# A change to a kernel

A Trainium2 kernel in raw Bass. Each change is traced through the code before it is run; then its result is given, and at the end why.

## The inputs

From the reference program:

~~~python
kernel_name = 'mk_seq_postln_d1_jaxref_r8_516b1a'
~~~

The reference program's inputs, by name, type and shape:

~~~text
L0_attn_X: float32 [8, 512, 128]
L0_attn_W_in: float32 [644, 128]
L0_attn_conv_w: float32 [384, 4]
L0_attn_conv_b: float32 [384]
L0_attn_dt_bias: float32 [4]
L0_attn_A_log: float32 [4]
L0_attn_D: float32 [4]
L0_attn_norm_w: float32 [256]
L0_attn_W_out: float32 [128, 256]
L0_ffn_w_qkv: float32 [128, 384]
L0_ffn_w_o: float32 [128, 128]
L0_ffn_g1: float32 [128]
L0_ffn_b1: float32 [128]
L0_ffn_wg: float32 [128, 8]
L0_ffn_w1: float32 [8, 128, 512]
L0_ffn_bb1: float32 [8, 512]
L0_ffn_w2: float32 [8, 512, 128]
L0_ffn_bb2: float32 [8, 128]
L0_ffn_g2: float32 [128]
L0_ffn_b2: float32 [128]
~~~

## The kernel

This version passes the check below. Parts that the changes do not touch are left out, as marked.

~~~python
import numpy as np
import concourse.bass as bass
from concourse import mybir
from contextlib import ExitStack
F32 = mybir.dt.float32
BF16 = mybir.dt.bfloat16
U32 = mybir.dt.uint32
ALU = mybir.AluOpType
ACT = mybir.ActivationFunctionType
AX = mybir.AxisListType
P = 128
BATCH, SEQ, D = 8, 512, 128
TILES = SEQ // P
EPS = 1e-5
DI, NS, MH, HD, TAPS = 256, 64, 4, 64, 4
# ... lines 16 to 19 left out
AH, DH = 16, 8
PARTS = 3
# ... lines 22 to 25 left out
SCALE = (DH ** -0.5, 1.0)
class Row:
    def __init__(self, it, p):
        self.it, self.p = it, p
    def __call__(self, per, k):
        return self.it * (2 * per) + (self.p * per + k)
# ... lines 32 to 47 left out
        self.row, self.n = row, 0
# ... lines 49 to 74 left out
        self.first = -(-nc.sbuf_base // 32) * 32
# ... lines 76 to 107 left out
def mamba_layer(nc, X, W_in, conv_w, conv_b, dt_bias, A_log, Dskip, norm_w, W_out, b2, w_qkv, x1_dram, x1b_dram, qk_parts, v_dram, qk):
    sems = []
    with ExitStack() as ctx:
# ... lines 111 to 128 left out
        ident = sb("ident", [P, P])
        ones = sb("ones", [P, P])
        upto = sb("upto", [P, P])
        after = sb("after", [P, P])
# ... lines 133 to 136 left out
        xT = sb("xT", [P, SEQ])
# ... lines 138 to 169 left out
        x1 = [sb(f"x1o{p}", [P, TILES, D]) for p in range(2)]
# ... lines 171 to 173 left out
        wqk = sb("wqk", [P, 2, DH, AH])
        x1T = sb("x1T", [P, SEQ])
        part = [[sb(f"part{n}{p}", [P, PARTS, SEQ], BF16) for p in range(2)] for n in range(2)]
        rest = [sb(f"rest{n}", [P, SEQ]) for n in range(2)]
        v = [sb(f"v_a{p}", [P, TILES, D]) for p in range(2)]
        ps = ctx.enter_context(nc.psum_tensor("psA", [P, 8, 512], F32))
        def bank(k, n=1):
            return ps[:, k:k + n, :].rearrange("p k n -> p (k n)")
        w_in_sem, proj_loaded = sem("weights_loaded"), sem("projections_loaded")
        consts = sem("constants_made")
        setup_ps = sem("setup_transposed")
        setup_sb = sem("setup_copied")
        x_in = [sem(f"x_loaded{k}") for k in range(XBUF)]
        x1_used = [sem(f"x1_stored{p}") for p in range(2)]
        b2_loaded, x1b_ready, x1b_used = sem("b2_loaded"), sem("x1b_ready"), [sem(f"x1b_stored{p}") for p in range(2)]
        xT_ps, xT_sb, conv_ps, dt_ps, z_ps = sem("xT_ps"), sem("xT_sb"), sem("conv_ps"), sem("dt_ps"), sem("z_ps")
        tap0, conv_done, silu = sem("tap0"), sem("conv_done"), sem("silu")
        c_moved, u_ready, ln_ready, a_ready = [sem(f"c_moved{p}") for p in range(2)], sem("u_ready"), sem("ln_ready"), sem("a_ready")
        xtr_ps, bctr_ps, btok_ready = sem("xtr_ps"), sem("bctr_ps"), sem("btok_ready")
        xdt_ready, dx_ready = sem("xdt_ready"), sem("dx_ready")
        cs_ps, ecs_ready = sem("cs_ps"), sem("ecs_ready")
        ra_ready, seg_ps, decay_ready, m_ready, xw_ready = sem("ra_ready"), sem("seg_ps"), sem("decay_ready"), sem("m_ready"), sem("xw_ready")
        g_ps, hn_ps, h_ready = sem("g_ps"), sem("hn_ps"), sem("h_ready")
        intra_ps, intra_read, inter_ps = sem("intra_ps"), sem("intra_read"), sem("inter_ps")
        y_ready, ss_ready, rstd_ready = sem("y_ready"), sem("ss_ready"), sem("rstd_ready")
        yT_ps, yT_sb, o_ps = sem("yT_ps"), sem("yT_sb"), sem("o_ps")
        r_ready, var_ready, rstd2_ready, x1_ready = sem("r_ready"), sem("var_ready"), sem("rstd2_ready"), sem("x1_ready")
        front_own, scan_own, tail_own, act_own, pool_own = sem("front_own"), sem("scan_own"), sem("tail_own"), sem("act_own"), sem("pool_own")
        wqkv_loaded, w_ordered = sem("wqkv_loaded"), sem("wqk_ordered")
        x1T_ps, x1T_sb, qk_ps, v_ps, v_sb = sem("x1T_ps"), sem("x1T_sb"), sem("qk_ps"), sem("v_ps"), sem("v_sb")
        first_part, rest_ready, second_part, third_part = sem("first_part"), sem("rest_ready"), sem("second_part"), sem("third_part")
        stored = [sem(f"qkv_stored{p}") for p in range(2)]
        sp_passed, pool_passed, dve_passed = sem("sp_passed_a"), sem("pool_passed_a"), sem("dve_passed_a")
        block = ctx.enter_context(nc.Block())
        x_rows = X.rearrange("b (t p) d -> b p t d", p=P)
        x1_rows = x1_dram.rearrange("b (t p) d -> b p t d", p=P)
        x1b_rows = x1b_dram.rearrange("b (t p) d -> b p t d", p=P)
# ... lines 211 to 216 stand in the diff
                pe.wait_ge(decay_ready, row(4, c - 1))
            nc.tensor.matmul(bank(4 + c % 2), after[:, :], ra[c % 2][:, :, :].rearrange("p h n -> p (h n)"),
                             start=True, stop=False)
            nc.tensor.matmul(bank(4 + c % 2).rearrange("p (h n) -> p h n", n=P), hide[:, :],
                             ident16[:, :].unsqueeze(1).broadcast_to([P, MH, P]), start=False, stop=True).then_inc(seg_ps, 1)
        def intra(pe, row, c):
# ... lines 223 to 234 stand in the diff
            ins.then_inc(intra_ps, 1)
        def first_scores(pe, *units):
            for u in units:
                if u % (NMAX // GROUPS) == 0:
# ... lines 239 to 244 stand in the diff
                qk.scores(u, 0, bank(FIRST_BANK[u]))
        def first_maxima(dve, *units):
            for u in units:
                dve.wait_ge(qk.s_ps, u + 1)
                qk.largest(u, bank(FIRST_BANK[u]))
        def turn_x1(pe, b):
            pe.wait_ge(x1_ready, b + 1)
# ... lines 252 to 276 stand in the diff
        def _(sp):
            sp.dma_start(win[:, :, :], W_in[0:PROJ - MH, :].rearrange("(c p) d -> p c d", p=P)).then_inc(proj_loaded, 16)
            sp.dma_start(win_dt[:, :], W_in[PROJ - MH:PROJ, :]).then_inc(proj_loaded, 16)
            sp.dma_start(wout[:, :], W_out).then_inc(proj_loaded, 16)
            sp.dma_start(xin[0][:, :, :], x_rows[0]).then_inc(x_in[0], 16)
            sp.dma_start(nw[:, :], norm_w.rearrange("(k p) -> p k", p=P), allow_slow_non_contiguous=True).then_inc(w_in_sem, 16)
            sp.dma_start(cw[:, :, :], conv_w.rearrange("(c p) k -> p c k", p=P)).then_inc(w_in_sem, 16)
            sp.dma_start(cb[:, :], conv_b.rearrange("(c p) -> p c", p=P), allow_slow_non_contiguous=True).then_inc(w_in_sem, 16)
            sp.dma_start(dtb[:, :], over_partitions(dt_bias)).then_inc(w_in_sem, 16)
            sp.dma_start(a_log[:, :], over_partitions(A_log)).then_inc(w_in_sem, 16)
            sp.dma_start(dskip[:, :], over_partitions(Dskip)).then_inc(w_in_sem, 16)
            sp.dma_start(xin[1][:, :, :], x_rows[1]).then_inc(x_in[1], 16)
            sp.dma_start(b2b[:, :], over_partitions(b2)).then_inc(b2_loaded, 16)
            sp.dma_start(wqkv[:, :], w_qkv).then_inc(wqkv_loaded, 16)
            sp.wait_ge(consts, 12)
            for q in range(2):
                sp.dma_start(qk.k[q][QK_ROWS:MAX_ROWS, :, :], kones[:, :].unsqueeze(1).broadcast_to([PARTS, AH, SEQ])).then_inc(qk.kones_loaded, 16)
            def store_qkv(b):
                for n in range(2):
                    sp.wait_ge(third_part, 2 * b + n + 1)
                    sp.dma_start(qk_parts[n][b].rearrange("s c n -> c s n"), part[n][b % 2][:, :, :]).then_inc(stored[b % 2], 16)
                sp.wait_ge(v_sb, b + 1)
                sp.dma_start(v_rows[b], v[b % 2][:, :, :]).then_inc(stored[b % 2], 16)
            def load_qk(b):
                sp.wait_ge(stored[b % 2], 48)
                for g in range(GROUPS):
                    for s in range(PARTS):
                        qk.load_q(sp, qk_parts[0], b, g, s)
                        qk.load_k(sp, qk_parts[1], b, g, s)
# ... lines 306 to 308 left out
            def move_c(it, p):
                row, q = Row(it, p), p % 2
                wait_apart(sp, silu, row(3, 2), sp_passed)
# ... lines 312 to 316 left out
            def body(it, p, first, load, last):
# ... lines 318 to 323 left out
                if not first:
                    sp.wait_ge(x1_ready, before(1, 1))
                    sp.dma_start(x1_rows[it * 2 + p - 1], x1[(p - 1) % 2][:, :, :]).then_inc(x1_used[(p - 1) % 2], 16)
# ... lines 327 to 342 left out
            sp.dma_start(x1_rows[BATCH - 1], x1[1][:, :, :]).then_inc(x1_used[1], 16)
# ... lines 344 to 352 left out
        def _(pool):
            nc.gpsimd.memset(ones[:, :], 1.0).then_inc(consts, 1)
            pool.wait_ge(consts, 1)
            nc.gpsimd.affine_select(out=ident[:, :], in_=ones[:, :], compare_op=ALU.is_equal, fill=0.0, base=0,
# ... lines 357 to 382 left out
            def xw_step(row, c):
# ... lines 384 to 386 left out
                pool.wait_ge(decay_ready, row(4, c + 1))
# ... lines 388 to 406 left out
            def shift(b):
# ... lines 408 to 412 left out
                nc.gpsimd.tensor_tensor(x1b[b % 2][:, :, :], x1[b % 2][:, :, :], b2b[:, :].unsqueeze(1).broadcast_to([P, TILES, D]),
                                        ALU.add).then_inc(x1b_ready, 1)
            def split(b, n):
                pool.wait_ge(rest_ready, 2 * b + n + 1)
                nc.gpsimd.tensor_copy(part[n][b % 2][:, 1, :], rest[n][:, :]).then_inc(second_part, 1)
                pool.wait_ge(second_part, 2 * b + n + 1)
                nc.gpsimd.tensor_tensor(part[n][b % 2][:, 2, :], rest[n][:, :], part[n][b % 2][:, 1, :],
                                        ALU.subtract).then_inc(third_part, 1)
            def body(it, p, first, last):
                row, before, next_row = Row(it, p), Row(it, p - 1), Row(it, p + 1)
# ... lines 423 to 436 left out
                if not last:
                    ra_step(next_row, 0)
# ... lines 439 to 447 left out
        def _(act):
            act.wait_ge(w_in_sem, 16 * 6)
            nc.scalar.activation(a_neg[:, :], a_log[:, :], ACT.Exp).then_inc(setup_sb, 1)
            def xT_copy(b):
                act.wait_ge(xT_ps, b + 1)
                if b:
                    act.wait_ge(z_ps, b)
                nc.scalar.activation(xT[:, :], bank(x_bank(b)), ACT.Copy).then_inc(xT_sb, 1)
            def newest_tap(row, c):
                act.wait_ge(conv_ps, row(3, c + 1))
                act.wait_ge(silu, row(3, 0))
                nc.scalar.activation(acc[:, c, :], bank(6 + c % 2), ACT.Identity, bias=cb[:, c:c + 1],
                                     scale=cw[:, c, TAPS - 1:TAPS]).then_inc(tap0, 1)
            def softplus_exp(row):
                act.wait_ge(u_ready, row(3, 2))
                nc.scalar.activation(eu[:, :, :], absu[:, :, :], ACT.Exp, scale=-1.0).then_inc(ln_ready, 1)
            def softplus_ln(row):
                act.wait_ge(u_ready, row(3, 3))
                nc.scalar.activation(lnu[:, :, :], one_e[:, :, :], ACT.Ln).then_inc(ln_ready, 1)
            def silus(it, p):
                row, before, q = Row(it, p), Row(it, p - 1), p % 2
                old = not (isinstance(it, int) and it * 2 + p < 2)
                act.wait_ge(conv_done, row(3, 2))
                if old:
                    act.wait_ge(intra_ps, before(4, 0))
                nc.scalar.activation(xc[q][:, :, :], acc[:, 0:2, :], ACT.Silu).then_inc(silu, 1)
                act.wait_ge(conv_done, row(3, 3))
                if old:
                    act.wait_ge(c_moved[q], (it + p // 2) * 16)
                    act.wait_ge(bctr_ps, before(1, 0))
                    act.wait_ge(g_ps, before(1, 0))
                nc.scalar.activation(bc[q][:, :], acc[:, 2, :], ACT.Silu).then_inc(silu, 1)
                act.wait_ge(z_ps, row(1, 1))
                if old:
                    act.wait_ge(y_ready, before(1, 0))
                nc.scalar.activation(zs[q][:, :, :].rearrange("p t n -> p (t n)"), bank(6, 2), ACT.Silu).then_inc(silu, 1)
            def cumulative(row):
                act.wait_ge(cs_ps, row(1, 1))
                act.wait_ge(y_ready, row(1, 0))
                nc.scalar.activation(ecs[:, :, :].rearrange("p t h -> p (t h)"), bank(3)[:, 16:32], ACT.Exp).then_inc(act_own, 1)
                nc.scalar.activation(etot[:, :, :].rearrange("p t h -> p (t h)"), bank(3)[0:NS, 32:48], ACT.Exp).then_inc(ecs_ready, 1)
            def decays(row, c):
                act.wait_ge(seg_ps, row(4, c + 1))
                used = row(4, c - 1)
                if not (isinstance(used, int) and used <= 0):
                    act.wait_ge(m_ready, used)
                    act.wait_ge(xw_ready, row(3, max(c - 1, 0)))
                nc.scalar.activation(decay[c % 2][:, :, :].rearrange("p h n -> p (h n)"), bank(4 + c % 2),
                                     ACT.Exp).then_inc(decay_ready, 1)
            def b_copy(row):
                act.wait_ge(bctr_ps, row(1, 1))
                act.wait_ge(hn_ps, row(3, 0))
                nc.scalar.activation(btok[:, :, :], bank(2).rearrange("p (t n) -> p t n", t=TILES)[:, :, 0:NS],
                                     ACT.Copy).then_inc(btok_ready, 1)
            def squares(row, half):
                act.wait_ge(y_ready, row(1, 1))
                act.wait_ge(rstd_ready, row(1, 0))
                for t in range(2 * half, 2 * half + 2):
                    if t >= 1:
                        act.wait_ge(ss_ready, row(4, t))
                    nc.scalar.activation(sq[:, :], y[:, t, :], ACT.Square, accum_out=ss[:, t:t + 1]).then_inc(ss_ready, 1)
            def yT_copy(row):
                act.wait_ge(yT_ps, row(1, 1))
                act.wait_ge(o_ps, row(1, 0))
                nc.scalar.activation(yT[:, :, :].rearrange("p k n -> p (k n)"), bank(4, 2), ACT.Copy).then_inc(yT_sb, 1)
            def x1T_copy(b):
# ... lines 514 to 529 stand in the diff
                newest_tap(start, c)
            softplus_exp(start)
            newest_tap(start, 2)
            softplus_ln(start)
            silus(0, 0)
# ... lines 535 to 562 stand in the diff
                    silus(it, p + 1)
                if it * 2 + p + 2 < BATCH:
                    xT_copy(it * 2 + p + 2)
            all_rows(act, body)
            squares(Row(BATCH // 2 - 1, 1), 0)
# ... lines 568 to 574 stand in the diff
        def _(dve):
            dve.wait_ge(setup_ps, 1)
            nc.vector.tensor_copy(winT[:, :], bank(0, 2)[:, 0:PROJ]).then_inc(setup_sb, 1)
            dve.wait_ge(w_in_sem, 16 * 6)
            for k in range(2):
                nc.vector.tensor_scalar(woutT[:, k, :], bank(2)[:, k * P:(k + 1) * P], nw[:, k:k + 1], 0.5,
                                        ALU.mult, ALU.mult).then_inc(setup_sb, 1)
            dve.wait_ge(consts, 8)
            dve.wait_ge(setup_sb, 4)
# ... lines 584 to 595 stand in the diff
            def taps(row, c):
                dve.wait_ge(tap0, row(3, c + 1))
                for k in range(TAPS - 1):
                    s = TAPS - 1 - k
                    if k:
                        front.wait()
                    ins = nc.vector.scalar_tensor_tensor(out=acc[:, c, s:SEQ], in0=bank(6 + c % 2)[:, 0:SEQ - s],
                                                         scalar=cw[:, c, k:k + 1], in1=acc[:, c, s:SEQ],
                                                         op0=ALU.mult, op1=ALU.add)
                    if k < TAPS - 2:
                        front.add(ins)
                    else:
                        ins.then_inc(conv_done, 1)
            def steps_e(row):
                dve.wait_ge(ln_ready, row(2, 1))
                nc.vector.tensor_scalar(one_e[:, :, :], eu[:, :, :], 1.0, None, ALU.add).then_inc(u_ready, 1)
            def steps_dt(row):
                dve.wait_ge(u_ready, row(3, 3))
                front.add(nc.vector.tensor_scalar(den[:, :, :], one_e[:, :, :], -1.0, 1e-30, ALU.add, ALU.max))
                front.wait()
                front.add(nc.vector.reciprocal(den[:, :, :], den[:, :, :]))
                front.wait()
                dve.wait_ge(ln_ready, row(2, 2))
                front.add(nc.vector.tensor_tensor(lnu[:, :, :], lnu[:, :, :], den[:, :, :], ALU.mult))
                front.wait()
                front.add(nc.vector.tensor_scalar(den[:, :, :], one_e[:, :, :], 1.0, None, ALU.is_equal))
                front.wait()
                front.add(nc.vector.tensor_tensor(lnu[:, :, :], lnu[:, :, :], den[:, :, :], ALU.add))
                front.wait()
                front.add(nc.vector.tensor_tensor(lnu[:, :, :], lnu[:, :, :], eu[:, :, :], ALU.mult))
# ... lines 626 to 636 left out
            def x_by_token(row):
# ... lines 638 to 646 left out
                nc.vector.tensor_tensor(dx[:, :, :].rearrange("p t (h d) -> p t h d", h=MH), bank(0, 2).rearrange("p (t h d) -> p t h d", t=TILES, h=MH),
                                        dskip[:, :].unsqueeze(1).unsqueeze(3).broadcast_to([P, TILES, MH, HD]),
                                        ALU.mult).then_inc(dx_ready, 1)
            def masked(row, c):
                dve.wait_ge(g_ps, row(1, 1))
                dve.wait_ge(decay_ready, row(4, c + 1))
# ... lines 653 to 656 left out
            def states(row):
# ... lines 658 to 662 left out
                nc.vector.tensor_copy(hs[0:NS, 1, :], bank(2)[0:NS, 0:DI]).then_inc(h_ready, 1)
                for c in range(1, TILES - 1):
                    dve.wait_ge(h_ready, row(3, c))
# ... lines 666 to 670 left out
                    nc.vector.tensor_tensor(hs[0:NS, c + 1, :], hs[0:NS, c + 1, :], src, ALU.add).then_inc(h_ready, 1)
            def y_steps(row, p):
# ... lines 673 to 675 left out
                nc.vector.tensor_tensor(y[:, :, :].rearrange("p t n -> p (t n)"), bank(0, 2),
                                        dx[:, :, :].rearrange("p t n -> p (t n)"), ALU.add).then_inc(intra_read, 1)
# ... lines 678 to 683 left out
                dve.wait_ge(intra_read, row(1, 1))
                scan.add(nc.vector.tensor_tensor(y[:, 1:TILES, :], y[:, 1:TILES, :], t1[:, 1:TILES, :], ALU.add))
                scan.wait()
                dve.wait_ge(silu, row(3, 3))
# ... lines 688 to 699 left out
                    if t == TILES - 1:
                        ins.then_inc(r_ready, 1)
                    else:
                        tail.add(ins)
                tail.wait()
                dve.wait_ge(r_ready, row(1, 1))
                for t in range(TILES):
                    ins = nc.vector.bn_stats(bst[:, t, :], r[:, t, :])
                tail.add(ins)
                dve.wait_ge(rstd2_ready, row(1, 0))
                tail.wait_apart(dve_passed)
                for t in range(TILES):
                    ins = nc.vector.bn_aggr(mv[:, t, :], bst[:, t, :])
                ins.then_inc(var_ready, 1)
                tail.end()
            def normalise(row, it, p):
                dve.wait_ge(var_ready, row(1, 1))
                dve.wait_ge(rstd2_ready, row(1, 1))
                dve.wait_ge(x1_used[p % 2], (it + p // 2) * 16)
                if it * 2 + p >= 2:
                    dve.wait_ge(x1b_ready, it * 2 + p - 1)
                    dve.wait_ge(x1T_ps, it * 2 + p - 1)
                for t in range(TILES):
                    ins = nc.vector.scalar_tensor_tensor(out=x1[p % 2][:, t, :], in0=r[:, t, :], scalar=mv[:, t, 0:1],
                                                         in1=rstd2[:, t:t + 1].broadcast_to([P, D]),
                                                         op0=ALU.subtract, op1=ALU.mult)
                ins.then_inc(x1_ready, 1)
            def rests(b):
                for n in range(2):
# ... lines 729 to 741 stand in the diff
            taps(start, 2)
            steps_dt(start)
# ... lines 744 to 754 stand in the diff
                if not last:
                    steps_e(next_row)
                if not last:
# ... lines 758 to 765 stand in the diff
                if not last:
                    taps(next_row, 1)
                masked(row, 3)
                if last:
                    first_maxima(dve, 4)
                states(row)
                if not last:
                    taps(next_row, 2)
                y_steps(row, p)
                if not last:
                    steps_dt(next_row)
            all_rows(dve, body)
            end = Row(BATCH // 2 - 1, 1)
            first_maxima(dve, *range(5, 11))
            residual(end, BATCH - 1)
            rests(BATCH - 2)
            first_maxima(dve, 11, 12, 13)
            normalise(end, BATCH // 2 - 1, 1)
            first_maxima(dve, *range(14, 20))
            rests(BATCH - 1)
            first_maxima(dve, *range(20, FIRST_UNITS))
        @block.tensor
        def _(pe):
            pe.wait_ge(proj_loaded, 16 * 3)
            pe.wait_ge(consts, 2)
            for c in range(PROJ // P):
                nc.tensor.transpose(bank(0, 2)[:, c * P:(c + 1) * P], win[:, c, :], ident[:, :])
            nc.tensor.transpose(bank(1)[:, P:P + MH], win_dt[:, :], ident[0:MH, 0:MH])
            for k in range(2):
                ins = nc.tensor.transpose(bank(2)[:, k * P:(k + 1) * P], wout[:, k * P:(k + 1) * P], ident[:, :])
            ins.then_inc(setup_ps, 1)
            def turn_x(b):
                pe.wait_ge(x_in[b % XBUF], 16 * (b // XBUF + 1))
                if b == 1:
                    pe.wait_ge(setup_sb, 5)
                if b >= 2:
                    pe.wait_ge(h_ready, 3 * (b - 1))
                for t in range(TILES):
# ... lines 804 to 820 stand in the diff
                pe.wait_ge(conv_done, row(3, 3))
                for t in range(TILES):
                    ins = nc.tensor.matmul(bank(6, 2)[:, t * DI:(t + 1) * DI], xT[:, t * P:(t + 1) * P],
                                           winT[:, 0:DI], start=True, stop=True)
                ins.then_inc(z_ps, 1)
            def turn_xc(row, p):
                pe.wait_ge(silu, row(3, 1))
                pe.wait_ge(intra_read, row(1, 0))
                for t in range(TILES):
                    for k in range(2):
                        ins = nc.tensor.transpose(bank(0, 2)[:, t * DI + k * P:t * DI + (k + 1) * P],
                                                  xc[p % 2][:, k, t * P:(t + 1) * P], ident[:, :])
                ins.then_inc(xtr_ps, 1)
# ... lines 834 to 845 stand in the diff
                for t in range(TILES):
                    ins = nc.tensor.matmul(bank(3)[:, t * P:(t + 1) * P], bc[q][:, t * P:(t + 1) * P],
                                           cz[q][:, t * P:(t + 1) * P], start=True, stop=True)
                ins.then_inc(g_ps, 1)
            def turn_bc(row, p):
                pe.wait_ge(r_ready, row(1, 0))
                for t in range(TILES):
                    ins = nc.tensor.transpose(bank(2)[:, t * P:(t + 1) * P], bc[p % 2][:, t * P:(t + 1) * P], ident[:, :])
                ins.then_inc(bctr_ps, 1)
            def state(row, c):
                pe.wait_ge(btok_ready, row(1, 1))
                pe.wait_ge(xw_ready, row(3, c + 1))
                if c == 2:
                    pe.wait_ge(m_ready, row(4, 4))
                out = bank(2)[0:NS, c * DI:(c + 1) * DI] if c < 2 else bank(3)[0:NS, 0:DI]
# ... lines 861 to 866 stand in the diff
                                     start=True, stop=True).then_inc(inter_ps, 1)
            def turn_y(row):
                pe.wait_ge(y_ready, row(1, 1))
                for t in range(TILES):
                    for k in range(2):
                        ins = nc.tensor.transpose(bank(4 + k)[:, t * P:(t + 1) * P], y[:, t, k * P:(k + 1) * P], ident[:, :])
                ins.then_inc(yT_ps, 1)
            def out_projection(row):
                pe.wait_ge(yT_sb, row(1, 1))
                for t in range(TILES):
                    for k in range(2):
                        ins = nc.tensor.matmul(bank(2)[:, t * P:(t + 1) * P], yT[:, k, t * P:(t + 1) * P],
                                               woutT[:, k, :], start=(k == 0), stop=(k == 1))
                ins.then_inc(o_ps, 1)
            turn_x(0)
            pe.wait_ge(setup_sb, 5)
            pe.wait_ge(consts, 11)
            start = Row(0, 0)
            project_dt(start)
            for c in range(CH):
                conv(start, c)
            turn_x(1)
            project_z(start)
# ... lines 890 to 897 stand in the diff
                if not first:
                    out_projection(before)
# ... lines 900 to 916 stand in the diff
                state(row, 1)
# ... lines 918 to 925 stand in the diff
                if not last:
                    conv(next_row, 2)
                intra(pe, row, 1)
                if last:
                    first_scores(pe, 4)
                state(row, 2)
                intra(pe, row, 2)
                intra(pe, row, 3)
                from_states(row, p)
                if it * 2 + p + 2 < BATCH:
                    turn_x(it * 2 + p + 2)
                if not last:
                    project_z(next_row)
                    turn_xc(next_row, p + 1)
# ... lines 940 to 955 stand in the diff
    end_stage(nc, sems)
E, TOPK, F = 8, 2, 512
FC = F // P
TOKENS = BATCH * SEQ
ALL_TILES = TOKENS // P
PAY = D + 2
RESULTS = TOPK * TOKENS
NOWHERE = 1 << 20
SPLIT = 6
PART_ROWS = (SPLIT, BATCH - SPLIT)
REGION = [rows * SEQ + P for rows in PART_ROWS]
BASE = [0, E * REGION[0] + P]
SLOTS = BASE[1] + E * REGION[1] + P
PART_TILES = [TOPK * TILES * rows + E - 1 for rows in PART_ROWS]
FIRST_TILE = [0, PART_TILES[0]]
JOBS = sum(PART_TILES)
CHAIN = 21
LOGITS_READ, COUNTED, DIFFERENCE, MOVED = 1, 13, 14, 16
PLAN = 25
CONSTS = 17
RING = 12
BIAS = D + FC
EXP_UNITS = [(g, kt, h, n) for g in range(GROUPS) for kt, n in ((0, 1), (1, 1), (2, 2), (3, 4)) for h in range(0, 4, n)]
NEXP, STEPS = len(EXP_UNITS), GROUPS * TILES
EXP_COUNT = NEXP + 1
LAST_UNIT = {g * TILES + kt: u for u, (g, kt, _, _) in enumerate(EXP_UNITS)}
PBUF = 4
MAX_DONE_AT = 36
PV_LAG = 5
# ... lines 985 to 1008 left out
def schedule(b):
    out, done = [], 0
    last_unit = LAST_UNIT
    for slot in range(NEXP):
        out.append(("exp", slot))
        upto = min(NMAX, (slot + 1) * NMAX // MAX_DONE_AT)
        out += [("max", u) for u in range(done, upto)]
        done = upto
# ... lines 1017 to 1026 left out
    assert done == NMAX
# ... lines 1028 to 1049 left out
def attention_and_experts(nc, x1_dram, x1b_dram, q_parts, k_parts, v_dram, qk, w_o, g1, b1, wg, w1, bb1, w2, bb2, g2, slots, results, out):
    sems = []
    with ExitStack() as ctx:
# ... lines 1053 to 1063 left out
        ident = sb("ident_c", [P, P])
# ... lines 1065 to 1153 left out
        gain_done, h_ready = sem("gain_done"), sem("att_h_ready")
# ... lines 1155 to 1165 left out
        y_ps, y_ready, gated = sem("y_ps"), sem("ey_ready"), sem("gated")
# ... lines 1167 to 1182 left out
        def part(b):
# ... lines 1184 to 1200 left out
        def copy_h(sp, it, p):
            q = p % 2
            sp.wait_ge(h_ready, Row(it, p)(1, 1))
# ... lines 1204 to 1215 left out
        def _(sp):
# ... lines 1217 to 1223 left out
            def body(it, p, first, loads, last):
                row = Row(it, p)
                if not first:
                    sp.wait_ge(h_ready, Row(it, p - 1)(1, 0))
# ... lines 1228 to 1257 left out
            def load_tile(j):
                for g in range(2):
                    if j == FIRST_TILE[g]:
                        sp.wait_ge(planned[g], PLAN)
                        for b in range(BATCH):
                            if part(b) == g:
# ... lines 1264 to 1290 left out
            sp.wait_ge(h_ready, BATCH - 2)
# ... lines 1292 to 1325 left out
        def _(pool):
# ... lines 1327 to 1329 left out
            nc.gpsimd.affine_select(out=ident[:, :], in_=ones[:, :], compare_op=ALU.is_equal, fill=0.0, base=0,
# ... lines 1331 to 1370 left out
            def gain(it, p):
# ... lines 1372 to 1378 left out
                nc.gpsimd.tensor_tensor(pay[1][p % 2][:, :, 0:D], r[:, :, :], b1b[:, :].unsqueeze(1).broadcast_to([P, TILES, D]),
                                        ALU.add).then_inc(h_ready, 1)
# ... lines 1381 to 1450 left out
        def _(act):
# ... lines 1452 to 1460 left out
            def oT_copy(row, g):
                act.wait_ge(pv_ps, row(STEPS, TILES * g + TILES))
                act.wait_ge(oTt_ps, row(GROUPS, g))
                nc.scalar.activation(oT[:, :], ps[:, PV_BANK, :], ACT.Copy).then_inc(oT_sb, 1)
            def oT2_copy(row):
                act.wait_ge(oT2_ps, row(1, 1))
                act.wait_ge(o_ps, row(1, 0))
                nc.scalar.activation(oT2[:, :], ps[:, MISC, :], ACT.Copy).then_inc(oT2_sb, 1)
            def hT_copy(it, p):
# ... lines 1470 to 1472 left out
                nc.scalar.activation(hT[:, :], ps[:, MISC, :], ACT.Copy).then_inc(hT_sb, 1)
                act.wait_ge(h_ready, row(1, 1))
                for k in range(TOPK):
                    nc.scalar.activation(pay[k][q][:, :, D:D + 1].bitcast(U32).rearrange("p t a -> p (t a)"), rows_of[:, k, row_tiles(it, p)],
                                         ACT.Copy).then_inc(ids_ready, 1)
# ... lines 1478 to 1480 left out
            def turned(j):
                act.wait_ge(ehT_ps, j + 1)
                wait(act, up_ps, j - 1)
                nc.scalar.activation(hTe[j % 2][:, :], ps[:, ht_bank(j), 0:P], ACT.Copy).then_inc(ehT_sb, 1)
# ... lines 1485 to 1488 left out
            def gate_result(j):
                act.wait_ge(y_ready, j + 1)
                nc.scalar.activation(y[j % RING][:, :], y[j % RING][:, :], ACT.Copy, scale=hin[j % RING][:, D + 1:D + 2]).then_inc(gated, 1)
            def first_norm(b, half):
# ... lines 1493 to 1495 left out
                for t in range(2 * half, 2 * half + 2):
                    ins = nc.scalar.activation(n1[q][:, t, :], s1[q][:, t, :], ACT.Identity, bias=shift[0][q][:, t:t + 1],
                                               scale=lrs[0][q][:, t:t + 1])
                if half:
                    ins.then_inc(n1_ready, 1)
            def second_norm(b, half):
# ... lines 1502 to 1504 left out
                for t in range(2 * half, 2 * half + 2):
                    ins = nc.scalar.activation(o[q][:, t, :], rl[q][:, t, :], ACT.Identity, bias=shift[1][q][:, t:t + 1],
                                               scale=lrs[1][q][:, t:t + 1])
# ... lines 1508 to 1538 left out
        def _(dve):
# ... lines 1540 to 1588 left out
            def choose(it, p, i):
# ... lines 1590 to 1618 left out
                elif i == 14:
                    dve.wait_ge(pos_ps, row(1, 1))
                    ins = v.tensor_tensor(pos[:, :, :], ps[:, MISC, 0:TILES * E].rearrange("p (t e) -> p t e", e=E),
                                          by_tile(count[part(it * 2 + p)][:, :].unsqueeze(1)), ALU.add)
                elif i == 15:
                    ends = count[part(it * 2 + p)]
# ... lines 1625 to 1804 left out
        def _(pe):
# ... lines 1806 to 1813 left out
            def max_rows(row):
                wait_apart(pe, mx_ready, row(NMAX, NMAX), pe_passed)
                nc.tensor.transpose(ps[0:TILES * AH, MISC, 0:P], mx[:, :, :].rearrange("p h t -> p (h t)"),
                                    ident[:, :]).then_inc(mxT_ps, 1)
# ... lines 1818 to 1849 left out
            def heads(row, g):
                pe.wait_ge(oT_sb, row(GROUPS, g + 1))
                pe.wait_ge(otok_ready, row(2 * GROUPS, 2 * g))
                for t in range(TILES):
                    ins = nc.tensor.transpose(ps[:, MISC, t * P:(t + 1) * P], oT[:, t * P:(t + 1) * P], ident[:, :])
                ins.then_inc(oTt_ps, 1)
            def out_proj(row):
                pe.wait_ge(otok_ready, row(2 * GROUPS, 2 * GROUPS))
                for t in range(TILES):
                    ins = nc.tensor.transpose(ps[:, MISC, t * P:(t + 1) * P], otok[:, t, :], ident[:, :])
# ... lines 1860 to 1866 left out
            def turn_h(it, p):
                pe.wait_ge(h_ready, Row(it, p)(1, 1))
                for t in range(TILES):
                    ins = nc.tensor.transpose(ps[:, MISC, t * P:(t + 1) * P], pay[1][p % 2][:, t, 0:D], ident[:, :])
# ... lines 1871 to 1894 left out
            def turn(j):
# ... lines 1896 to 1899 left out
                nc.tensor.transpose(ps[:, ht_bank(j), 0:P], hin[j % RING][:, 0:D], ident[:, :]).then_inc(ehT_ps, 1)
# ... lines 1901 to 1977 left out
def layer(nc, X, W_in, conv_w, conv_b, dt_bias, A_log, Dskip, norm_w, W_out,
# ... lines 1979 to 1981 left out
    x1 = dram("x1_rows", (BATCH, SEQ, D))
# ... lines 1983 to 1988 left out
    with ExitStack() as ctx:
        qk = QueryKeys(nc, ctx)
        mamba_layer(nc, X, W_in, conv_w, conv_b, dt_bias, A_log, Dskip, norm_w, W_out, b2, w_qkv, x1, x1b, (q_parts, k_parts), v, qk)
        attention_and_experts(nc, x1, x1b, q_parts, k_parts, v, qk, w_o, g1, b1, wg, w1, bb1, w2, bb2, g2, slots, results, out)
# ... lines 1993 to 2009 left out
~~~

## The check

Each version is built for the chip and then run in the instruction-level simulator with its race detector on. The run must end, and the outputs must be finite and agree with the reference within bounds. A version can fail by a data race, a semaphore race, a deadlock, NaN or inf, wrong values, a read of memory that it has not written, or a refusal by the build. The simulator fills memory that was never written with NaN and refuses most reads of bytes that still belong to an earlier tile.

## Change 1, to the kernel above

~~~diff
--- before.py
+++ after.py
@@ -211,6 +211,12 @@
         v_rows = v_dram.rearrange("b (t p) d -> b p t d", p=P)
         def x_bank(b):
             return 2 if b else 6
+        def x1_bank(b):
+            return 4 if b < BATCH - 1 else 0
+        def qk_bank(b, n):
+            return 6 + n if b < BATCH - 2 else 1 - n
+        def v_bank(b):
+            return 3 if b < BATCH - 2 else 1
         def seg(pe, row, c):
             pe.wait_ge(ra_ready, row(4, c + 1))
             if c >= 2:
@@ -223,12 +229,6 @@
             pe.wait_ge(m_ready, row(4, c + 1))
             if c == 0:
                 pe.wait_ge(dx_ready, row(1, 1))
-            done = row(1, 1) - 2
-            if done > 0:
-                if c == 0:
-                    pe.wait_ge(rest_ready, 2 * done)
-                if c == 2:
-                    pe.wait_ge(v_sb, done)
             for h in range(MH):
                 ins = nc.tensor.matmul(bank(0, 2)[:, c * DI + h * HD:c * DI + (h + 1) * HD], mm[c][:, h, :],
                                        xdt[:, c, h * HD:(h + 1) * HD], start=True, stop=True)
@@ -239,6 +239,7 @@
                     pe.wait_ge(qk.loaded[0][u // (NMAX // GROUPS)], QK_LOADS)
                 if u == 0:
                     pe.wait_ge(silu, 3 * BATCH)
+                    pe.wait_ge(rest_ready, 2 * (BATCH - 2))
                 used = [k for k in range(u) if FIRST_BANK[k] == FIRST_BANK[u]]
                 if used:
                     pe.wait_ge(qk.mx_ready, used[-1] + 1)
@@ -252,25 +253,30 @@
             if b == BATCH - 1:
                 pe.wait_ge(rest_ready, 2 * b)
             else:
-                pe.wait_ge(dx_ready, min(b + 3, BATCH))
-            if b == BATCH - 2:
-                pe.wait_ge(intra_read, BATCH)
+                pe.wait_ge(decay_ready, 4 * (b + 1) + 3)
             for t in range(TILES):
-                ins = nc.tensor.transpose(bank(0)[:, t * P:(t + 1) * P], x1[b % 2][:, t, :], ident[:, :])
+                ins = nc.tensor.transpose(bank(x1_bank(b))[:, t * P:(t + 1) * P], x1[b % 2][:, t, :], ident[:, :])
             ins.then_inc(x1T_ps, 1)
-        def project_qk(pe, b):
+        def project_qk(pe, b, n):
             pe.wait_ge(x1T_sb, b + 1)
             if b == 0:
                 pe.wait_ge(w_ordered, 2)
-            if b == BATCH - 1:
+            if b < BATCH - 2:
+                pe.wait_ge(silu, 3 * (b + 3))
+            elif b == BATCH - 2:
+                pe.wait_ge(intra_read, BATCH)
+            else:
                 pe.wait_ge(v_sb, b)
-            for n in range(2):
-                nc.tensor.matmul(bank(1 - n), wqk[:, n, :, :].rearrange("p d h -> p (d h)"), x1T[:, :],
-                                 start=True, stop=True).then_inc(qk_ps, 1)
+            nc.tensor.matmul(bank(qk_bank(b, n)), wqk[:, n, :, :].rearrange("p d h -> p (d h)"), x1T[:, :],
+                             start=True, stop=True).then_inc(qk_ps, 1)
         def project_v(pe, b):
-            pe.wait_ge(rest_ready, 2 * b + 1)
+            pe.wait_ge(x1T_sb, b + 1)
+            if b < BATCH - 2:
+                pe.wait_ge(h_ready, 3 * (b + 2))
+            else:
+                pe.wait_ge(rest_ready, 2 * b + 1)
             for t in range(TILES):
-                ins = nc.tensor.matmul(bank(1)[:, t * P:(t + 1) * P], x1T[:, t * P:(t + 1) * P],
+                ins = nc.tensor.matmul(bank(v_bank(b))[:, t * P:(t + 1) * P], x1T[:, t * P:(t + 1) * P],
                                        wqkv[:, 2 * D:3 * D], start=True, stop=True)
             ins.then_inc(v_ps, 1)
         @block.sync
@@ -514,16 +520,17 @@
                 act.wait_ge(x1T_ps, b + 1)
                 if b:
                     act.wait_ge(v_ps, b)
-                nc.scalar.activation(x1T[:, :], bank(0), ACT.Copy).then_inc(x1T_sb, 1)
+                    act.wait_ge(qk_ps, 2 * b)
+                nc.scalar.activation(x1T[:, :], bank(x1_bank(b)), ACT.Copy).then_inc(x1T_sb, 1)
             def first_parts(b):
                 if b >= 2:
                     act.wait_ge(stored[b % 2], 48 * (b // 2))
                 for n in range(2):
                     act.wait_ge(qk_ps, 2 * b + n + 1)
-                    nc.scalar.activation(part[n][b % 2][:, 0, :], bank(1 - n), ACT.Copy, scale=SCALE[n]).then_inc(first_part, 1)
+                    nc.scalar.activation(part[n][b % 2][:, 0, :], bank(qk_bank(b, n)), ACT.Copy, scale=SCALE[n]).then_inc(first_part, 1)
             def v_copy(b):
                 act.wait_ge(v_ps, b + 1)
-                nc.scalar.activation(v[b % 2][:, :, :].rearrange("p t n -> p (t n)"), bank(1), ACT.Copy).then_inc(v_sb, 1)
+                nc.scalar.activation(v[b % 2][:, :, :].rearrange("p t n -> p (t n)"), bank(v_bank(b)), ACT.Copy).then_inc(v_sb, 1)
             start = Row(0, 0)
             xT_copy(0)
             for c in range(2):
@@ -535,28 +542,29 @@
             xT_copy(1)
             def body(it, p, first, last):
                 row, before, next_row = Row(it, p), Row(it, p - 1), Row(it, p + 1)
+                old = it * 2 + p - 2
+                if old >= 0:
+                    v_copy(old)
                 if not first:
                     squares(before, 0)
                     yT_copy(before)
+                if old >= 0:
+                    first_parts(old)
+                if not first:
                     squares(before, 1)
                 cumulative(row)
                 decays(row, 0)
                 decays(row, 1)
-                old = it * 2 + p - 2
-                if old >= 0:
-                    x1T_copy(old)
                 b_copy(row)
                 if not last:
                     softplus_exp(next_row)
                     newest_tap(next_row, 0)
-                if old >= 0:
-                    first_parts(old)
                 decays(row, 2)
                 if not last:
                     newest_tap(next_row, 1)
-                if old >= 0:
-                    v_copy(old)
                 decays(row, 3)
+                if not first:
+                    x1T_copy(it * 2 + p - 1)
                 if not last:
                     newest_tap(next_row, 2)
                     softplus_ln(next_row)
@@ -568,7 +576,8 @@
             yT_copy(Row(BATCH // 2 - 1, 1))
             squares(Row(BATCH // 2 - 1, 1), 1)
             for b in (BATCH - 2, BATCH - 1):
-                x1T_copy(b)
+                if b == BATCH - 1:
+                    x1T_copy(b)
                 first_parts(b)
                 v_copy(b)
         @block.vector
@@ -584,12 +593,13 @@
             nc.vector.tensor_scalar(a_neg[:, :], a_neg[:, :], -1.0, None, ALU.mult).then_inc(setup_sb, 1)
             dve.wait_ge(setup_sb, 5)
             front, scan, tail = Chain(dve, front_own, 13), Chain(dve, scan_own, 4), Chain(dve, tail_own, 4)
-            def steps_u(row):
+            def step_u(row):
                 front.begin(row)
                 dve.wait_ge(dt_ps, row(1, 1))
                 dve.wait_ge(a_ready, row(1, 0))
-                nc.vector.tensor_tensor(u[:, :, :], bank(7)[:, 0:16].rearrange("p (t h) -> p t h", t=TILES),
+                nc.vector.tensor_tensor(u[:, :, :], bank(3)[:, 48:64].rearrange("p (t h) -> p t h", t=TILES),
                                         dtb[:, :].unsqueeze(1).broadcast_to([P, TILES, MH]), ALU.add).then_inc(u_ready, 1)
+            def step_abs(row):
                 dve.wait_ge(u_ready, row(3, 1))
                 nc.vector.scalar_tensor_tensor(out=absu[:, :, :], in0=u[:, :, :], scalar=-1.0, in1=u[:, :, :],
                                                op0=ALU.mult, op1=ALU.max).then_inc(u_ready, 1)
@@ -729,13 +739,14 @@
                     dve.wait_ge(first_part, 2 * b + n + 1)
                     if b:
                         dve.wait_ge(third_part, 2 * (b - 1) + n + 1)
-                    nc.vector.scalar_tensor_tensor(out=rest[n][:, :], in0=bank(1 - n), scalar=SCALE[n], in1=part[n][b % 2][:, 0, :],
+                    nc.vector.scalar_tensor_tensor(out=rest[n][:, :], in0=bank(qk_bank(b, n)), scalar=SCALE[n], in1=part[n][b % 2][:, 0, :],
                                                    op0=ALU.mult, op1=ALU.subtract).then_inc(rest_ready, 1)
             dve.wait_ge(wqkv_loaded, 16)
             for n in range(2):
                 nc.vector.tensor_copy(wqk[:, n, :, :], wqkv[:, n * D:(n + 1) * D].rearrange("p (h d) -> p d h", d=DH)).then_inc(w_ordered, 1)
             start = Row(0, 0)
-            steps_u(start)
+            step_u(start)
+            step_abs(start)
             taps(start, 0)
             steps_e(start)
             taps(start, 1)
@@ -744,11 +755,15 @@
             def body(it, p, first, last):
                 row, before, next_row = Row(it, p), Row(it, p - 1), Row(it, p + 1)
                 x_by_token(row)
+                if not last:
+                    step_u(next_row)
+                if it * 2 + p >= 2:
+                    rests(it * 2 + p - 2)
                 if not first:
                     residual(before, it * 2 + p - 1)
                 masked(row, 0)
                 if not last:
-                    steps_u(next_row)
+                    step_abs(next_row)
                 masked(row, 1)
                 if last:
                     first_maxima(dve, 0, 1, 2)
@@ -758,8 +773,6 @@
                     taps(next_row, 0)
                 if not first:
                     normalise(before, it, p - 1)
-                if it * 2 + p >= 2:
-                    rests(it * 2 + p - 2)
                 masked(row, 2)
                 if last:
                     first_maxima(dve, 3)
@@ -804,17 +817,18 @@
                     ins = nc.tensor.transpose(bank(x_bank(b))[:, t * P:(t + 1) * P], xin[b % XBUF][:, t, :], ident[:, :])
                 ins.then_inc(xT_ps, 1)
             def conv(row, c):
-                if c == 1:
-                    pe.wait_ge(u_ready, row(3, 1))
-                if c == 2:
+                if c < 2:
+                    pe.wait_ge(silu, row(3, 0))
+                    if row(1, 0) >= 3:
+                        pe.wait_ge(rest_ready, 2 * (row(1, 0) - 3) + c + 1)
+                else:
                     pe.wait_ge(conv_done, row(3, 1))
                 nc.tensor.matmul(bank(6 + c % 2), winT[:, DI + c * P:DI + (c + 1) * P], xT[:, :],
                                  start=True, stop=True).then_inc(conv_ps, 1)
             def project_dt(row):
                 pe.wait_ge(xT_sb, row(1, 1))
-                pe.wait_ge(silu, row(3, 0))
-                for t in range(TILES):
-                    ins = nc.tensor.matmul(bank(7)[:, t * MH:(t + 1) * MH], xT[:, t * P:(t + 1) * P],
+                for t in range(TILES):
+                    ins = nc.tensor.matmul(bank(3)[:, 48 + t * MH:48 + (t + 1) * MH], xT[:, t * P:(t + 1) * P],
                                            winT[:, PROJ - MH:PROJ], start=True, stop=True)
                 ins.then_inc(dt_ps, 1)
             def project_z(row):
@@ -834,12 +848,16 @@
             def sums(row):
                 pe.wait_ge(a_ready, row(1, 1))
                 pe.wait_ge(h_ready, row(3, 0))
+                if row(1, 0) >= 2:
+                    pe.wait_ge(v_sb, row(1, 0) - 1)
                 nc.tensor.matmul(bank(3)[:, 16:32], upto[:, :], a[:, :, :].rearrange("p t h -> p (t h)"),
                                  start=True, stop=True)
                 nc.tensor.matmul(bank(3)[0:NS, 32:48], ones[:, 0:NS], a[:, :, :].rearrange("p t h -> p (t h)"),
                                  start=True, stop=True).then_inc(cs_ps, 1)
             def c_by_b(row, it, p):
                 q = p % 2
+                if it * 2 + p < BATCH - 1:
+                    pe.wait_ge(u_ready, Row(it, p + 1)(3, 1))
                 pe.wait_ge(silu, row(3, 2))
                 pe.wait_ge(c_moved[q], (it + p // 2 + 1) * 16)
                 pe.wait_ge(ecs_ready, row(1, 1))
@@ -861,6 +879,8 @@
                 nc.tensor.matmul(out, btok[:, c, :], xw[:, c, :], start=True, stop=True).then_inc(hn_ps, 1)
             def from_states(row, p):
                 pe.wait_ge(decay_ready, row(4, 4))
+                if row(1, 0) > 0:
+                    pe.wait_ge(x1T_sb, row(1, 0))
                 for c in range(1, TILES):
                     pe.wait_ge(h_ready, row(3, c))
                     nc.tensor.matmul(bank(4, 2)[:, c * DI:(c + 1) * DI], cz[p % 2][:, c * P:(c + 1) * P], hs[:, c, :],
@@ -890,8 +910,14 @@
             turn_xc(start, 0)
             def body(it, p, first, last):
                 row, before, next_row = Row(it, p), Row(it, p - 1), Row(it, p + 1)
+                old = it * 2 + p - 2
+                if old >= 0:
+                    project_v(pe, old)
+                    project_qk(pe, old, 0)
                 if not first:
                     turn_y(before)
+                if old >= 0:
+                    project_qk(pe, old, 1)
                 sums(row)
                 if not last:
                     project_dt(next_row)
@@ -900,17 +926,12 @@
                 seg(pe, row, 0)
                 c_by_b(row, it, p)
                 seg(pe, row, 1)
-                old = it * 2 + p - 2
-                if old >= 0:
-                    turn_x1(pe, old)
                 turn_bc(row, p)
                 if last:
                     first_scores(pe, 0, 1)
-                state(row, 0)
                 if not last:
                     conv(next_row, 0)
-                if old >= 0:
-                    project_qk(pe, old)
+                state(row, 0)
                 seg(pe, row, 2)
                 if not last:
                     conv(next_row, 1)
@@ -918,8 +939,8 @@
                 seg(pe, row, 3)
                 if last:
                     first_scores(pe, 2)
-                if old >= 0:
-                    project_v(pe, old)
+                if not first:
+                    turn_x1(pe, it * 2 + p - 1)
                 if last:
                     first_scores(pe, 3)
                 intra(pe, row, 0)
@@ -940,16 +961,17 @@
             all_rows(pe, body)
             first_scores(pe, 5, 6, 7)
             turn_y(Row(BATCH // 2 - 1, 1))
-            turn_x1(pe, BATCH - 2)
             first_scores(pe, 8, 9, 10)
             out_projection(Row(BATCH // 2 - 1, 1))
-            project_qk(pe, BATCH - 2)
+            project_qk(pe, BATCH - 2, 0)
+            project_qk(pe, BATCH - 2, 1)
             first_scores(pe, 11)
             project_v(pe, BATCH - 2)
             first_scores(pe, 12, 13, 14, 15, 16)
             turn_x1(pe, BATCH - 1)
             first_scores(pe, 17, 18)
-            project_qk(pe, BATCH - 1)
+            project_qk(pe, BATCH - 1, 0)
+            project_qk(pe, BATCH - 1, 1)
             first_scores(pe, 19, 20)
             project_v(pe, BATCH - 1)
             first_scores(pe, *range(21, FIRST_UNITS))
~~~

### Trace

1. The diff in order.
- New `x1_bank` (4, or 0 for b=7), `qk_bank` (6+n, or 1-n for b≥6), `v_bank` (3, or 1 for b≥6).
- `intra` loses its `rest_ready` and `v_sb` waits.
- `first_scores` gains `rest_ready` ≥ 12 at u=0.
- `turn_x1`, `project_qk` and `project_v` get new banks and waits.
- ACT: `x1T_copy` also waits `qk_ps`. In the body, `v_copy(old)` comes first, `first_parts(old)` follows `yT_copy`, and `x1T_copy(i-1)` follows `decays(row, 3)`. The tail keeps `x1T_copy` for b=7 only.
- DVE: `steps_u` is split into `step_u` and `step_abs`, dt is read at bank 3 columns 48:64, and `rests` moves to an early place.
- PE: `conv` waits differ, `project_dt` writes bank 3 columns 48:64, and `sums`, `c_by_b` and `from_states` gain waits. The body and tail are reordered.

Below, i = it*2+p, so `row(per, k)` = per*i + k.

2. x1T in bank 4: does it meet `seg`? At i=1, `turn_x1(pe, 0)` waits `decay_ready` ≥ 4*1+3 = 7, which is `decays(row 1, 2)`, the last bank-4 read of that row. `seg(3)` uses bank 5. The next bank-4 writer, `from_states`, waits `x1T_sb` ≥ i = 1, given by `x1T_copy(0)` in the same body. At i=7 the numbers are 31 and 7. `turn_y(before)` comes still later. Closed by `pe.wait_ge(x1T_sb, row(1, 0))`.

3. The x1T buffer in SBUF: `x1T_copy(b)` waits `v_ps` ≥ b and `qk_ps` ≥ 2b. At i=4, b=3 needs `v_ps` 3 and `qk_ps` 6. PE body 4 began with `project_v(2)` and both `project_qk(2, n)`. No cycle, and the readers are covered.

4. qk in banks 6 and 7: at i=2, `project_qk(pe, 0, 0)` waits `silu` ≥ 9, the z silu of row 2 issued at the end of ACT body 1. `conv(next_row 3, c)` waits `rest_ready` ≥ 2*(3-3)+c+1 = 1, then 2. Bank 6 is n=0 and bank 7 is n=1, and `rests` reads in that order after `first_part`. For i=7 no conv follows, and first score unit 0 waits `rest_ready` 12, which covers b=5. `FIRST_BANK` itself is left out. The qk reads close.

5. v in bank 3: at i=2, `project_v(0)` waits `h_ready` ≥ 6, so all state reads of row 1 are over. The masked reads precede `states` on DVE, and dt of row 2 was read before `c_by_b` of row 1 through `u_ready`. `sums(2)` waits `v_sb` ≥ 1. At i=7 it waits for 6, given by `v_copy(5)`. Closed by the new `v_sb` wait.

6. dt in bank 3: `sums(row)` ends with `.then_inc(cs_ps, 1)`. ACT `cumulative` then waits `cs_ps` and `y_ready` and reads `bank(3)[:, 16:32]` and `bank(3)[0:NS, 32:48]`. Does `project_dt(next_row)`, issued straight after `sums`, wait for that read? Its only wait is `xT_sb` ≥ i+2. That copy stands on ACT before `cumulative(row)`: at i=0 it is the `xT_copy(1)` ahead of the loop. On PE, `ecs_ready` is waited for only in `c_by_b`, later. So PE writes bank 3 columns 48:64 with nothing ordering it against the ACT reads of the same bank, on quadrants both touch. The bytes are disjoint. The Trainium skill's PSUM page says that TensorE writing and ScalarE reading one bank and quadrant together raise a collision even at disjoint columns, and that the guard must be by bank.

7. Second pair on that bank: DVE `step_u(next_row)` reads columns 48:64 after `dt_ps`, while ACT may be in `cumulative(row)`. `step_u` waits `dt_ps` and `a_ready`, neither of which follows `ecs_ready`. Two readers from different engines in one bank are again unordered. The old dt place was bank 7, apart from `cumulative`. Neither place closes, and both start at i=0.

8. v in SBUF: `v_copy(b)` writes `v[b % 2]`, while SP stores `v[b % 2]` to `v_rows[b]` with `stored[b % 2]` += 16. Who waits for that store? `v_copy` waits only `v_ps`. The wait `act.wait_ge(stored[b % 2], 48 * (b // 2))` is in `first_parts(b)`. Before the change `first_parts(old)` preceded `v_copy(old)` on ACT, so it guarded both. Now `v_copy(old)` opens the body and `first_parts(old)` follows `yT_copy`.
- i=2, b=0: no earlier store.
- i=4, b=2: `v_copy(2)` overwrites `v[0]`, and `stored[0]` ≥ 48 is waited for only afterwards.
- i=6, b=4: it needs `stored[0]` ≥ 96. ACT has waited only for 48, in `first_parts(2)`.

9. Could another path carry the store's completion to ACT? `v_ps` 3 comes from `project_v(2)`, which waits `x1T_sb` and `h_ready`. `x1T_copy` waits `x1T_ps`, `v_ps` and `qk_ps`. `normalise` waits `x1_used`, which belongs to other DMAs. The Trainium skill's DMA page says that completion is not ordered between DMAs even on one queue. SP's `load_qk(b)` waits `stored[b % 2]` ≥ 48, never 96. It could at best cover b=2 and 3. Part of SP's body is left out, and a wait for 96 there could be an escape. In the printed lines, no wait for `stored[0]` ≥ 96 stands between the read of `v[0]` by the store of batch 2 and its overwrite by `v_copy(4)`.

10. Part buffers: `first_parts` keeps its `stored` wait. `rests` waits `third_part` of the previous batch before it rewrites `rest[n]`. Both close.

11. Tail: `project_qk(6, n)` writes banks 1 and 0 after `intra_read` ≥ 8. `project_v(6)` writes bank 1 after `rest_ready` 13. `turn_x1(7)` writes bank 0 after 14. `project_qk(7, 0)` waits `v_sb` 7, and `project_v(7)` waits 15. ACT runs `first_parts(6)` before `v_copy(6)`, so the store wait holds there. Closed.

12. Deadlock question: at the start of body i, PE waits `x1T_sb` i-1, `h_ready` 3i and `silu` 3(i+1), all produced in earlier bodies. ACT `v_copy` needs only `project_v`. DVE `step_u(next_row)` needs `project_dt(next_row)`, which needs `sums`, whose `v_sb` comes from ACT's first instruction. `rests` needs both qk projections and `first_parts`, which need `turn_y(before)` and `yT_copy`, whose `y_ready` dates from the previous body. `c_by_b` waits `u_ready` 3(i+1)+1, given by `step_u`, ahead of `masked(row, 0)`. No cycle appears.

13. Weighing: two faults of one kind. The dt write in bank 3 beside the `cumulative` reads is met first, in body 0, and recurs for every row that has a next one. The `v[b % 2]` overwrite ahead of its `stored` wait comes from i=4, with the printed waits clearly short at i=6. Values would probably come out right if the timing were kind, but the race detector should report unordered accesses. The forecast is a data race.

Verdict before the run: it fails with a data race (chance of passing: 10 in 100).

### Result

The version failed with a data race.

~~~text
PsumBankConflict: PSUM bank conflict (core 0): Activation READ(psA) and the earlier PE WRITE(psA) both use PSUM bank 3, partitions 0-31, and nothing orders them: the earlier instruction is PE instruction #41 and engine Activation is only synchronized with PE instructions through #37.
Prior Instruction I-2324 :  PE Matmult out=[dt.float32@psA_set+1596:[[4096, 128], [1, 4]]] in=[dt.float32@winT_set+640:[[644, 128], [1, 4]], dt.float32@xT_set+384:[[512, 128], [1, 128]]] start_tensor_calc=True stop_tensor_calc=True tile_size=(128, 128) tile_position=(0, 0)  update:S[dt_ps]++1
Current Instruction I-608 : ACT Activation wait:S[y_ready]>=0 out=[dt.float32@ecs_set:[[16, 128], [1, 16]]] in=[dt.float32@psA_set+1552:[[4096, 128], [1, 16]], 0, 1, 0] func=ActivationFunctionType.Exp  update:S[act_own]++1
~~~

## Trying a fix

Step 6 found this: offset 1596 is bank 3 column 60, the last dt matmul of `project_dt`; offset 1552 is column 16, the first read of `cumulative`. Step 8 found the `v` overwrite. The repairs are an `ecs_ready` wait before dt, which also settles step 7, and a `stored` wait before the body's `v_copy`.

~~~diff
--- before.py
+++ after.py
@@ -544,4 +544,6 @@
                 row, before, next_row = Row(it, p), Row(it, p - 1), Row(it, p + 1)
                 old = it * 2 + p - 2
+                if old >= 2:
+                    act.wait_ge(stored[old % 2], 48 * (old // 2))
                 if old >= 0:
                     v_copy(old)
@@ -828,4 +830,5 @@
             def project_dt(row):
                 pe.wait_ge(xT_sb, row(1, 1))
+                pe.wait_ge(ecs_ready, row(1, 0))
                 for t in range(TILES):
                     ins = nc.tensor.matmul(bank(3)[:, 48 + t * MH:48 + (t + 1) * MH], xT[:, t * P:(t + 1) * P],
~~~

For the next row, `row(1, 0)` is i + 1, the count `cumulative(row)` gives, so the dt write and the `step_u` read follow both ACT reads. `cumulative` needs `sums` and earlier ACT work, none of it the next dt, so no cycle appears. The `stored` wait comes before each overwrite of `v`; the tail has it in `first_parts`. What remains is the left-out `FIRST_BANK` and the SP and Pool order, which could hide another conflict. Chance of passing: 80 in 100.

The patched version passed the check.

The run confirms both hunks together: the bank conflict is gone and no other fault was reported. The patched version was not run on a chip. The dt hunk cures the fault; it gives up the overlap of `project_dt` with `cumulative`, and `out_projection` and `seg(pe, row, 0)`, which follow on PE, now stand behind that wait too. The `stored` hunk, which no run tested alone, guards an overwrite that the try treats as found, though step 9 left it to unprinted SP lines.

## Why change 1 failed

The rule that decides the case is that two engines must be ordered by PSUM bank and quadrant, not by address; both the message and the Trainium skill's PSUM page state it. Before the change dt lay in bank 7 behind a `silu` wait, so it did not share bank 3 with `cumulative`. A chip would be harmed if the accesses overlap: that page measures a collision error and wrong read data, even at disjoint columns.

The trace in hindsight. The forecast of a data race was right, and step 6 decided it, with the exact pair and body 0. Step 7's pair, the DVE and ACT reads of bank 3, is real in the printed code; the message does not name it, and the `ecs_ready` wait orders it too.

Step 2 calls `decays(row 1, 2)` the last bank-4 read of that row. It is the last one before the x1T write; `yT_copy` of the same row reads banks 4 and 5 later, in the next body. The closure of step 2 does not depend on this.

Step 8 is sound on the printed ACT order, but whether the overwrite is a fault rests on left-out SP lines. No run reported that overwrite, so it is not shown to be a fault. Step 13 still ranks it as one of "two faults of one kind", firmer than step 9 allows. The pass of the patched version supports the closures of steps 2 to 5 and 10 to 12 in the simulator only.

To carry over. When a small PSUM result moves into a bank that another engine uses at other columns, check that accesses by different engines to one quadrant of that bank, reads and writes alike, are ordered by semaphores, disjoint columns included.
